# A change to a kernel

A Trainium2 kernel in Tile for eight cores. Each change is traced through the code before it is run; then its result is given, and at the end why.

## The inputs

From the reference program:

~~~python
kernel_name = 'mk_macaron_d1_jaxref_r4_055775'
_drawn_inputs = setup_float32
def setup_float32(seed: int=0):
    np.random.seed(seed)
    _w = jnp.asarray
    def _L0_attn_setup():
        import jax, jax.numpy as jnp
        import numpy as np
        D_MODEL = 256
        D_STATE = 16
        D_CONV = 4
        EXPAND = 2
        D_INNER = D_MODEL * EXPAND
        B_SZ = 2
        SEQ = 1024
        key = jax.random.key(0)
        ks = jax.random.split(key, 11)
        rn = lambda i, shape, scale=1.0: jax.random.normal(ks[i], shape, jnp.float32) * scale
        return {'x': rn(0, (B_SZ, SEQ, D_MODEL)), 'W_in': rn(1, (D_MODEL, D_INNER), D_MODEL ** (-0.5)), 'b_in': rn(2, (D_INNER,), 0.01), 'conv_w': rn(3, (D_INNER, 1, D_CONV), 0.1), 'conv_b': rn(4, (D_INNER,), 0.01), 'A': rn(5, (D_STATE, D_STATE), 0.1), 'Bp': rn(6, (D_STATE,)), 'Cp': rn(7, (D_STATE,)), 'Dp': rn(8, (1,)), 'W_out': rn(9, (D_INNER, D_MODEL), D_INNER ** (-0.5)), 'b_out': rn(10, (D_MODEL,), 0.01)}
    _L0_attn_in = _L0_attn_setup()
    def _L0_ffn_setup():
        import jax, jax.numpy as jnp
        import numpy as np
        B, S, H, F, E = (1, 512, 256, 512, 8)
        def _swiglu(x, wg, wu, wd):
            return jax.nn.silu(x @ wg.T) * (x @ wu.T) @ wd.T
        key = jax.random.key(0)
        ks = jax.random.split(key, 8)
        sc = 1.0 / np.sqrt(H)
        scf = 1.0 / np.sqrt(F)
        return {'hidden_states': jax.random.normal(ks[0], (B, S, H), jnp.float32), 'gate_w': jax.random.normal(ks[1], (E, H), jnp.float32) * sc, 'shared_gate': jax.random.normal(ks[2], (F, H), jnp.float32) * sc, 'shared_up': jax.random.normal(ks[3], (F, H), jnp.float32) * sc, 'shared_down': jax.random.normal(ks[4], (H, F), jnp.float32) * scf, 'r_gate': jax.random.normal(ks[5], (E, F, H), jnp.float32) * sc, 'r_up': jax.random.normal(ks[6], (E, F, H), jnp.float32) * sc, 'r_down': jax.random.normal(ks[7], (E, H, F), jnp.float32) * scf}
    _L0_ffn_in = _L0_ffn_setup()
    _d = {'L0_attn_x': _L0_attn_in['x'], 'L0_attn_W_in': _L0_attn_in['W_in'], 'L0_attn_b_in': _L0_attn_in['b_in'], 'L0_attn_conv_w': _L0_attn_in['conv_w'], 'L0_attn_conv_b': _L0_attn_in['conv_b'], 'L0_attn_A': _L0_attn_in['A'], 'L0_attn_Bp': _L0_attn_in['Bp'], 'L0_attn_Cp': _L0_attn_in['Cp'], 'L0_attn_Dp': _L0_attn_in['Dp'], 'L0_attn_W_out': _L0_attn_in['W_out'], 'L0_attn_b_out': _L0_attn_in['b_out'], 'L0_ffn_gate_w': _L0_ffn_in['gate_w'], 'L0_ffn_shared_gate': _L0_ffn_in['shared_gate'], 'L0_ffn_shared_up': _L0_ffn_in['shared_up'], 'L0_ffn_shared_down': _L0_ffn_in['shared_down'], 'L0_ffn_r_gate': _L0_ffn_in['r_gate'], 'L0_ffn_r_up': _L0_ffn_in['r_up'], 'L0_ffn_r_down': _L0_ffn_in['r_down']}
    _x0 = _d['L0_attn_x']
    _d['L0_attn_x'] = jax.random.normal(jax.random.fold_in(jax.random.key(0), 1), (2, 2048, 256), dtype=_x0.dtype)
    del _x0
    return _d
def setup_float32(seed=0):
    import zlib
    import numpy as np
    out = dict(_drawn_inputs(seed))
    spreads = {}
    factors = {'L0_attn_b_in': 5.005, 'L0_attn_b_out': 4.562}
    for name, (base, spread) in spreads.items():
        noise = np.random.default_rng([zlib.crc32(name.encode()), seed]).standard_normal(out[name].shape)
        drawn = base * np.exp(spread * noise) if base else spread * noise
        out[name] = jnp.asarray(drawn.astype(out[name].dtype))
    for name, factor in factors.items():
        out[name] = (out[name] * factor).astype(out[name].dtype)
    return out
def setup_inputs():
    return {k: jnp.asarray(v).astype(jnp.bfloat16) for k, v in setup_float32(0).items()}
~~~

## The kernel

This version passes the check below.

~~~python
import numpy as np
from concourse import bass, mybir
from concourse.alu_op_type import AluOpType as ALU
from concourse.libnrt import PhysicalAddress, get_dma_mask_from_physical, logical_to_physical_core_id
F32 = mybir.dt.float32
BF = mybir.dt.bfloat16
F16 = mybir.dt.float16
BF_NP = mybir.dt.np(BF)
ACTF = mybir.ActivationFunctionType
AX = mybir.AxisListType
ALLCORES = ("core_a", "core_b", "hbm")
CAP = 32
def input_shard_spec():
    return {
        "L0_attn_x": ("core_a", ("core_b", "hbm"), None),
        "L0_ffn_r_gate": (ALLCORES, None, None),
        "L0_ffn_r_up": (ALLCORES, None, None),
        "L0_ffn_r_down": (ALLCORES, None, None),
    }
def _tables():
    sel = np.zeros((8, 16, 384), np.float32)
    sel1 = np.zeros((8, 128, 8), np.float32)
    for me in range(8):
        q = me % 4
        for d in (1, 2, 3):
            if q - d >= 0:
                for i in range(16):
                    sel[me, i, (d - 1) * 128 + (me - d) * 16 + i] = 1.0
            sel1[me, :, 3 + d] = 1.0 if q >= d else 0.0
        if q >= 1:
            for j in range(3):
                sel1[me, (me - 1) * 16 + j, j] = 1.0
    cf = np.zeros((128, 64), np.float32)
    p = np.arange(128)
    cf[:, 0] = 128 * (p // 16) + p % 16
    cf[:, 1] = cf[:, 0] + 16
    cf[:, 8:16] = 8 - np.arange(8)
    cf[:, 16:20] = -0.5
    cf[0:16, 32:48] = np.eye(16)
    cb = np.zeros((128, 416), np.float32)
    cb[:, 0:128] = np.eye(128)
    cb[:, 128:256] = np.triu(np.ones((128, 128)), 1)
    cb[:, 256:384] = 1.0
    cb[:, 384:416] = np.tile(128.0 * np.arange(8), 4)[None, :]
    cb = cb.astype(BF_NP)
    ch = np.zeros((128, 384), np.float16)
    ch[:, 0:256] = 128 * (np.arange(256) // 32) + np.arange(256) % 32
    ch[:, 256:384] = np.eye(128)
    u16 = lambda a: np.ascontiguousarray(a).view(np.uint16)
    t1 = np.concatenate([u16(cb[:, 0:128]), u16(cf)], axis=1)
    t2 = np.concatenate([u16(cb[:, 128:416]), u16(ch)], axis=1)
    return sel, sel1, t1, t2
def kernel(tc, ins, outs):
    nc = tc.nc
    x = ins["L0_attn_x"]
    out = outs[0]
    groups = [list(range(8))]
    sel_np, sel1_np, t1_np, t2_np = _tables()
    sel_d = nc.inline_tensor(sel_np, "sel_tab")
    sel1_d = nc.inline_tensor(sel1_np, "sel1_tab")
    t1_d = nc.inline_tensor(t1_np, "tab1")
    t2_d = nc.inline_tensor(t2_np, "tab2")
    idf_d = nc.inline_tensor(np.eye(128, dtype=np.float32), "idf_tab")
    scr = nc.dram_tensor("kscr", [128 * 640], BF)
    with (
        tc.sbuf_pool(name="per", bufs=1) as per,
        tc.sbuf_pool(name="wk", bufs=2) as wk,
        tc.psum_pool(name="ps", bufs=6) as psp,
        tc.psum_pool(name="pset", bufs=2) as pset,
    ):
        def psum(shape, dt=F32):
            return psp.tile(shape, dt, tag="ps", name="ps")
        def psum_s(shape, dt=F32):
            return pset.tile(shape, dt, tag="pset", name="pset")
        pid = nc.sync.partition_id()
        gw = per.tile([8, 256], BF, name="gw")
        nc.scalar.dma_start(gw[:], ins["L0_ffn_gate_w"][:, :])
        x0b = per.tile([128, 4, 256], BF, name="x0b")
        nc.sync.dma_start(x0b[:], x[0].rearrange("(i p) d -> p i d", p=128))
        tab1 = per.tile([128, 256], mybir.dt.uint16, name="tab1")
        nc.scalar.dma_start(tab1[:], t1_d[:, :])
        A0 = per.tile([16, 16], BF, name="A0")
        nc.sync.dma_start(A0[:], ins["L0_attn_A"][:, :])
        bc = per.tile([16, 2], BF, name="bc")
        nc.scalar.dma_start(bc[:, 0:1], ins["L0_attn_Bp"][:].unsqueeze(1))
        nc.sync.dma_start(bc[:, 1:2], ins["L0_attn_Cp"][:].unsqueeze(1))
        allo = per.tile([128, 2, 8, 512], BF, name="allo")
        nc.vector.memset(allo[:, 0], 0.0)
        nc.gpsimd.memset(allo[:, 1], 0.0)
        nat = {}
        def load_nat(nm, src, p_tiles, free, eng):
            t = per.tile([128, p_tiles, free], BF, name=nm)
            eng.dma_start(t[:], src.rearrange("(t p) f -> p t f", p=128))
            nat[nm] = t
        nc.scalar.preload_act_table_set("silu_and_others")
        load_nat("sg", ins["L0_ffn_shared_gate"][:], 4, 256, nc.scalar)
        load_nat("su", ins["L0_ffn_shared_up"][:], 4, 256, nc.sync)
        tab2 = per.tile([128, 672], mybir.dt.uint16, name="tab2")
        nc.scalar.dma_start(tab2[:], t2_d[:, :])
        load_nat("ng", ins["L0_ffn_r_gate"][0], 4, 256, nc.scalar)
        load_nat("nu", ins["L0_ffn_r_up"][0], 4, 256, nc.sync)
        load_nat("nd", ins["L0_ffn_r_down"][0], 2, 512, nc.scalar)
        load_nat("sd", ins["L0_ffn_shared_down"][:], 2, 512, nc.sync)
        load_nat("win", ins["L0_attn_W_in"][:], 2, 512, nc.sync)
        load_nat("wout", ins["L0_attn_W_out"][:], 4, 256, nc.sync)
        dp = per.tile([1, 512], BF, name="dp")
        nc.gpsimd.memset(dp[:, 1:512], 0.0)
        nc.sync.dma_start(dp[:, 0:1], ins["L0_attn_Dp"][:].unsqueeze(0))
        selt = per.tile([16, 384], F32, name="selt")
        nc.sync.dma_start(selt[:], sel_d[bass.ds(pid, 1)].rearrange("a i f -> (a i) f"))
        sel1t = per.tile([128, 8], F32, name="sel1t")
        nc.sync.dma_start(sel1t[:], sel1_d[bass.ds(pid, 1)].rearrange("a i f -> (a i) f"))
        idf = per.tile([128, 128], F32, name="idf")
        nc.sync.dma_start(idf[:], idf_d[:, :])
        cw = per.tile([128, 4, 4], BF, name="cw")
        nc.sync.dma_start(cw[:], ins["L0_attn_conv_w"][:].rearrange("(t p) o j -> p t (o j)", p=128))
        rows = per.tile([1, 256], BF, name="rows")
        nc.sync.dma_start(rows[:], ins["L0_attn_b_out"][:].unsqueeze(0))
        bor = rows[:]
        boc = per.tile([128, 2], BF, name="boc")
        cb = per.tile([128, 2, 4], BF, name="cb")
        with nc.allow_non_contiguous_dma(reason="small"):
            nc.sync.dma_start(cb[:, 0, :], ins["L0_attn_conv_b"][:].rearrange("(t p) -> p t", p=128))
            nc.sync.dma_start(cb[:, 1, :], ins["L0_attn_b_in"][:].rearrange("(t p) -> p t", p=128))
            nc.sync.dma_start(boc[:], ins["L0_attn_b_out"][:].rearrange("(t p) -> p t", p=128))
        ident = tab1[:, 0:128].bitcast(BF)
        cf = tab1[:, 128:256].bitcast(F32)
        cbt = tab2[:, 0:288].bitcast(BF)
        ch16 = tab2[:, 288:672].bitcast(F16)
        tri = cbt[:, 0:128]
        ones_b = cbt[:, 128:256]
        e128 = cbt[0:1, 256:288]
        iota = ch16[:, 0:256]
        ident16 = ch16[:, 256:384]
        tg = cf[:, 0:2]
        w8 = cf[:, 8:16]
        id16f = cf[0:16, 32:48]
        gsum = per.tile([8, 1], F32, name="gsum")
        nc.vector.reduce_sum(gsum[:], gw[:], AX.X)
        nc.vector.tensor_scalar(gsum[:], gsum[:], 1.0 / 256, None, ALU.mult)
        gwc = per.tile([8, 256], F32, name="gwc")
        nc.vector.tensor_scalar(gwc[:], gw[:], gsum[:], None, ALU.subtract)
        xr0 = per.tile([128, 2, 512], BF, name="xr0")
        for h in range(2):
            ps = psum([128, 2, 256], BF)
            for j in range(2):
                for k in range(2):
                    nc.tensor.transpose(ps[:, k, j * 128:(j + 1) * 128], x0b[:, 2 * h + j, k * 128:(k + 1) * 128], ident)
            (nc.vector.tensor_copy if h else nc.scalar.copy)(xr0[:, :, h * 256:(h + 1) * 256], ps[:])
        gps = psum([128, 2, 8])
        for k in range(2):
            nc.tensor.matmul(gps[:, k, :], gwc[:, k * 128:(k + 1) * 128], id16f[0:8, 0:8], start=True, stop=True)
        gwf = per.tile([128, 2, 8], F32, name="gwf")
        nc.vector.tensor_copy(gwf[:], gps[:])
        gwh = per.tile([128, 2, 16], BF, name="gwh")
        nc.vector.tensor_copy(gwh[:, :, 0:8], gwf[:])
        nc.vector.tensor_sub(gwh[:, :, 8:16], gwf[:], gwh[:, :, 0:8])
        def transpose_w(dst, src, src_tiles, free, eng):
            n = free // 128
            ps = psum([128, n, src_tiles * 128], BF)
            for t in range(src_tiles):
                for k in range(n):
                    nc.tensor.transpose(ps[:, k, t * 128:(t + 1) * 128], src[:, t, k * 128:(k + 1) * 128], ident)
            if eng is nc.scalar:
                nc.scalar.copy(dst, ps[:])
            else:
                nc.vector.tensor_copy(dst, ps[:])
        WG = per.tile([128, 2, 512], BF, name="WG")
        WU = per.tile([128, 2, 512], BF, name="WU")
        WD = per.tile([128, 4, 256], BF, name="WD")
        SG = per.tile([128, 2, 512], BF, name="SG")
        SU = per.tile([128, 2, 512], BF, name="SU")
        SD = per.tile([128, 4, 256], BF, name="SD")
        def stats(src, tiles):
            n = len(tiles)
            st = wk.tile([128, n, 6], F32, name="st%d" % n)
            mv = wk.tile([128, n, 2], F32, name="mv%d" % n)
            for j, i in enumerate(tiles):
                nc.vector.bn_stats(st[:, j, :], src(i))
                nc.vector.bn_aggr(mv[:, j, :], st[:, j, :])
            ve = wk.tile([128, n], F32, name="ve%d" % n)
            nc.vector.tensor_scalar(ve[:], mv[:, :, 1], 1e-5, None, ALU.add)
            rstd = wk.tile([128, n], F32, name="rstd%d" % n)
            nc.gpsimd.tensor_tensor(rstd[:], ve[:], cf[:, 16:16 + n], ALU.pow)
            return mv, rstd
        class Ffn:
            pass
        def ffn_state(tag):
            f = Ffn()
            f.tag = tag
            f.xh = wk.tile([128, 4, 256], BF, name="xh")
            f.xT = wk.tile([128, 2, 512], BF, name="xT")
            f.PT = wk.tile([128, 2, 4, 128], BF, name="PT", bufs=1)
            f.xr = []
            return f
        def normalise(f, src, tiles, mv, rstd, pool=False):
            n = len(tiles)
            nmr = wk.tile([128, n], F32, name="nmr%d" % n)
            nc.vector.scalar_tensor_tensor(nmr[:], mv[:, :, 0], -1.0, rstd[:], ALU.mult, ALU.mult)
            for j, i in enumerate(tiles):
                if i % 2 and pool:
                    nc.gpsimd.tensor_scalar(f.xh[:, i, :], src(i), rstd[:, j:j + 1], nmr[:, j:j + 1], ALU.mult, ALU.add)
                elif i % 2:
                    nc.scalar.activation(f.xh[:, i, :], src(i), ACTF.Identity, bias=nmr[:, j:j + 1], scale=rstd[:, j:j + 1])
                else:
                    nc.vector.tensor_scalar(f.xh[:, i, :], src(i), rstd[:, j:j + 1], nmr[:, j:j + 1], ALU.mult, ALU.add)
        def transposed(f, tiles):
            for h in range(tiles[0] // 2, tiles[-1] // 2 + 1):
                ps = psum([128, 2, 256], BF)
                for j in range(2):
                    for k in range(2):
                        nc.tensor.transpose(ps[:, k, j * 128:(j + 1) * 128], f.xh[:, 2 * h + j, k * 128:(k + 1) * 128], ident)
                nc.scalar.copy(f.xT[:, :, h * 256:(h + 1) * 256], ps[:])
        def route(tiles, lg, rstd):
            n = len(tiles)
            T_ = lambda nm, shape, dt=F32: wk.tile([128, *shape], dt, name="%s%d" % (nm, n))
            lgs = T_("lgs", [n, 8])
            nc.vector.reduce_sum(lgs[:], lg[:].rearrange("p n (two e) -> p n e two", two=2), AX.X)
            mx = T_("mx", [n])
            nc.vector.reduce_max(mx[:], lgs[:], AX.X)
            eq = T_("eq", [n, 8])
            nc.vector.tensor_tensor(eq[:], lgs[:], mx[:].unsqueeze(2).to_broadcast([128, n, 8]), ALU.is_equal)
            nc.vector.tensor_mul(eq[:], eq[:], w8.unsqueeze(1).to_broadcast([128, n, 8]))
            m2 = T_("m2", [n])
            nc.vector.reduce_max(m2[:], eq[:], AX.X)
            oh = T_("oh", [n, 8], BF)
            nc.vector.tensor_tensor(oh[:], eq[:], m2[:].unsqueeze(2).to_broadcast([128, n, 8]), ALU.is_equal)
            rk = psum([128, n * 8])
            nc.tensor.matmul(rk[:], ones_b[0:1, :], e128[:, 0:n * 8], start=True, stop=False)
            nc.tensor.matmul(rk[:], tri, oh[:].rearrange("p i e -> p (i e)"), start=False, stop=True)
            mr = T_("mr", [n])
            nc.vector.tensor_mul(mr[:], mx[:], rstd[:])
            sc = T_("sc", [n])
            nc.scalar.activation(sc[:], mr[:], ACTF.Tanh, scale=0.5)
            nc.vector.tensor_scalar(sc[:], sc[:], 0.5, 0.5, ALU.mult, ALU.add)
            t1 = T_("t1", [n, 8])
            nc.vector.tensor_mul(t1[:], rk[:].rearrange("p (i e) -> p i e", e=8), oh[:])
            pos = T_("pos", [n])
            nc.vector.reduce_sum(pos[:], t1[:], AX.X)
            return pos, sc
        def dispatch(f, tiles, pos, sc):
            for j0 in range(0, len(tiles), 2):
                h = tiles[j0] // 2
                P = wk.tile([128, 2, 256], BF, name="P")
                for j in range(2):
                    nc.vector.tensor_scalar(P[:, j, :], iota, pos[:, j0 + j:j0 + j + 1], sc[:, j0 + j:j0 + j + 1], ALU.is_equal, ALU.mult)
                xs = wk.tile([128, 8, 2, 2, 32], BF, name="xs")
                for k in range(2):
                    dps = psum([128, 2, 256])
                    for j in range(2):
                        nc.tensor.matmul(dps[:, j, :], f.xh[:, 2 * h + j, k * 128:(k + 1) * 128], P[:, j, :], start=True, stop=True)
                    o = xs[:, :, k]
                    s = dps[:].rearrange("p j (e s) -> p e j s", e=8)
                    if k:
                        nc.vector.tensor_copy(o, s)
                    else:
                        nc.scalar.copy(o, s)
                r = wk.tile([128, 8, 128], BF, name="xr")
                f.xr.append(r)
                with tc.collective(replica_groups=groups, shared_outs=[r[:]], sems=1, stream="x%d" % h) as cc:
                    inc = cc.remote_dma_broadcast_einops(r[:], xs[:].rearrange("p e k j s -> p e (k j s)"), remote_sem=cc.sems[0],
                                                         rearrange="R p S f -> S p R f")
                    cc.wait_inc(cc.sems[0], inc, acquire=[r[:]])
        def onehots(f, tiles, pos):
            n = len(tiles)
            posb = wk.tile([128, n, 128], F16, name="posb%d" % n)
            nc.scalar.copy(posb[:], pos[:].unsqueeze(2).to_broadcast([128, n, 128]))
            pb = psum([128, n, 128])
            for j in range(n):
                nc.tensor.matmul(pb[:, j, :], posb[:, j, :], ident16, start=True, stop=True)
            for sh in range(2):
                nc.vector.tensor_scalar(f.PT[:, sh, tiles[0]:tiles[-1] + 1, :], pb[:], tg[:, sh:sh + 1], None, ALU.is_equal)
        def ffn_body(f, emit, mid=None):
            hs = wk.tile([128, 4, 512], BF, name="hs", bufs=1)
            hE = [wk.tile([128, 4, 512], BF, name="hE%d" % h, bufs=1) for h in range(2)]
            def gated(G, U_, rhs, dst, fi):
                fs = slice(fi * 128, (fi + 1) * 128)
                g = psum([128, 512])
                u = psum([128, 512])
                for W, o in ((G, g), (U_, u)):
                    for k in range(2):
                        nc.tensor.matmul(o[:], W[:, k, fs], rhs(k), start=k == 0, stop=k == 1)
                sg = wk.tile([128, 512], BF, name="sg")
                nc.scalar.activation(sg[:], g[:], ACTF.Silu)
                nc.vector.tensor_mul(dst, sg[:], u[:])
            def xview(h):
                v = f.xr[h][:].rearrange("p c (k t s) -> p k t c s", k=2, t=4)
                return lambda k: v[:, k]
            for fi in range(4):
                gated(SG, SU, lambda k: f.xT[:, k, :], hs[:, fi, :], fi)
            if mid is not None:
                mid()
            yr = []
            def down(h):
                ys = wk.tile([128, 4, 256], BF, name="ys")
                for tp in range(2):
                    y = psum([128, 2, 256])
                    for tt in range(2):
                        t = tp * 2 + tt
                        for fi in range(4):
                            nc.tensor.matmul(y[:, tt, :], hE[h][:, fi, t * 128:(t + 1) * 128], WD[:, fi, :], start=fi == 0, stop=fi == 3)
                    nc.scalar.copy(ys[:, tp * 2:tp * 2 + 2, :], y[:])
                r = wk.tile([128, 4, 256], BF, name="yr")
                yr.append(r)
                with tc.collective(replica_groups=groups, shared_outs=[r[:]], sems=1, stream="y%d" % h) as cc:
                    inc = cc.remote_dma_broadcast_einops(r[:], ys[:], remote_sem=cc.sems[0], rearrange="R (S p) t f -> S (R p) t f")
                    cc.wait_inc(cc.sems[0], inc, acquire=[r[:]])
            accs = {}
            def shared_down(h):
                a = psum([128, 2, 256])
                accs[h] = a
                for j in range(2):
                    i = 2 * h + j
                    for fi in range(4):
                        nc.tensor.matmul(a[:, j, :], hs[:, fi, i * 128:(i + 1) * 128], SD[:, fi, :],
                                         start=fi == 0 and j == 0, stop=False, skip_group_check=True)
            def combine(h):
                for j in range(2):
                    i = 2 * h + j
                    for sh in range(2):
                        nc.tensor.matmul(accs[h][:, j, :], f.PT[:, sh, i, :], yr[h][:, j * 2 + sh, :],
                                         start=False, stop=sh == 1, skip_group_check=True)
                emit(h, accs[h])
            for fi in range(4):
                gated(WG, WU, xview(0), hE[0][:, fi, :], fi)
            gated(WG, WU, xview(1), hE[1][:, 0, :], 0)
            down(0)
            for fi in range(1, 4):
                gated(WG, WU, xview(1), hE[1][:, fi, :], fi)
            shared_down(0)
            combine(0)
            down(1)
            shared_down(1)
            combine(1)
        RQ = per.tile([16, 520], F32, name="RQ")
        RL, Q = RQ[:, 0:128], RQ[:, 128:256]
        RLb = per.tile([16, 516], BF, name="RLb")
        RLl = per.tile([16, 512], BF, name="RLl")
        pw = {}
        pw[1] = per.tile([16, 32], F32, name="PP1")
        nc.scalar.activation(pw[1][:, 0:16], A0[:], ACTF.Tanh)
        tps = psum_s([16, 16])
        nc.tensor.matmul(tps[:], pw[1][:, 0:16], id16f, start=True, stop=True)
        nc.vector.tensor_copy(pw[1][:, 16:32], tps[:])
        nc.vector.tensor_copy(RL[:, 0:1], bc[:, 1:2])
        nc.vector.tensor_copy(Q[:, 127:128], bc[:, 0:1])
        def power(a, b):
            np_ = psum_s([16, 32])
            nc.tensor.matmul(np_[:, 0:16], pw[a][:, 16:32], pw[b][:, 0:16], start=True, stop=True)
            nc.tensor.matmul(np_[:, 16:32], pw[b][:, 0:16], pw[a][:, 16:32], start=True, stop=True)
            pw[a + b] = per.tile([16, 32], F32, name="PP%d" % (a + b))
            nc.vector.tensor_copy(pw[a + b][:], np_[:])
        def doubling(m):
            power(m, m)
            r = psum_s([16, 2, 64])
            nc.tensor.matmul(r[:, 0, 0:m], pw[m][:, 0:16], RL[:, 0:m], start=True, stop=True)
            nc.tensor.matmul(r[:, 1, 0:m], pw[m][:, 16:32], Q[:, 128 - m:128], start=True, stop=True)
            gap = 256 - 3 * m
            nc.vector.tensor_copy(RQ[:, m:m + 2 * gap].rearrange("p (two x) -> p two x", two=2)[:, :, 0:m] if True
                                  else bass.AP(RQ.tensor, RQ[:, m:m + 1].offset, [[512, 16], [gap, 2], [1, m]]), r[:, :, 0:m])
        f1 = ffn_state("a")
        all4 = [0, 1, 2, 3]
        src0 = lambda i: x0b[:, i, :]
        mv, rstd = stats(src0, all4)
        lg = psum([128, 4, 16])
        for i in range(4):
            for k in range(2):
                nc.tensor.matmul(lg[:, i, :], xr0[:, k, i * 128:(i + 1) * 128], gwh[:, k, :], start=k == 0, stop=k == 1)
        pos, sc = route(all4, lg, rstd)
        transpose_w(SG[:], nat["sg"], 4, 256, nc.scalar)
        transpose_w(SU[:], nat["su"], 4, 256, nc.scalar)
        normalise(f1, src0, all4, mv, rstd, True)
        transposed(f1, all4)
        transpose_w(WG[:], nat["ng"], 4, 256, nc.scalar)
        dispatch(f1, all4, pos, sc)
        for m in (1, 2, 4, 8, 16, 32, 64):
            doubling(m)
        power(128, 128)
        power(256, 128)
        power(256, 256)
        power(512, 512)
        transpose_w(WU[:], nat["nu"], 4, 256, nc.scalar)
        transpose_w(WD[:], nat["nd"], 2, 512, nc.vector)
        transpose_w(SD[:], nat["sd"], 2, 512, nc.scalar)
        rl = psum_s([16, 512])
        nc.tensor.matmul(rl[:, 0:128], id16f, RL, start=True, stop=True)
        for m in (128, 256, 384):
            nc.tensor.matmul(rl[:, m:m + 128], pw[m][:, 0:16], RL, start=True, stop=True)
        nc.scalar.copy(RLb[:, 0:512], rl[:])
        nc.vector.tensor_sub(RLl[:], rl[:], RLb[:, 0:512])
        r = psum_s([16, 8])
        nc.tensor.matmul(r[:, 0:1], pw[512][:, 0:16], RL[:, 0:1], start=True, stop=True)
        nc.vector.tensor_copy(RLb[:, 512:513], r[:, 0:1])
        bpb = per.tile([16, 128], BF, name="bpb")
        nc.vector.tensor_copy(bpb[:], bc[:, 0:1].to_broadcast([16, 128]))
        kps = psum_s([128, 512])
        nc.tensor.matmul(kps[:], bpb[:], RLb[:, 0:512], start=True, stop=False)
        nc.tensor.matmul(kps[:], ones_b[0:1, :], dp[:], start=False, stop=False)
        nc.tensor.matmul(kps[:], bpb[:], RLl[:], start=False, stop=True)
        kb = per.tile([128, 640], BF, name="kb")
        nc.gpsimd.memset(kb[:, 0:128], 0.0)
        nc.scalar.copy(kb[:, 128:640], kps[:])
        nc.sync.dma_start(scr[:].rearrange("(p f) -> p f", p=128), kb[:])
        T = per.tile([128, 512], BF, name="T")
        skew = bass.AP(scr, 128, [[639, 128], [1, 512]])
        nc.sync.dma_start(T[:], skew)
        PW = per.tile([128, 4, 48], BF, name="PW")
        nc.vector.memset(PW[:], 0.0)
        qT = psum_s([128, 4, 16])
        for c in range(4):
            rhs = pw[128 * (3 - c)][:, 16:32] if c < 3 else id16f
            nc.tensor.matmul(qT[:, c, :], Q, rhs, start=True, stop=True)
            nc.vector.tensor_copy(PW[:, c, 32:35], T[:, 509 - 128 * c:512 - 128 * c])
        nc.vector.tensor_copy(PW[:, :, 0:16], qT[:])
        hs3 = per.tile([16, 4], F32, name="hs3")
        r = psum_s([16, 8])
        for c in range(4):
            nc.tensor.matmul(r[:, 0:1], PW[:, c, 0:16], ones_b[:, 0:1], start=c == 0, stop=c == 3)
        nc.vector.tensor_copy(hs3[:, 0:1], r[:, 0:1])
        for d in range(2):
            r = psum_s([16, 8])
            nc.tensor.matmul(r[:, 0:1], pw[512][:, 16:32], hs3[:, d:d + 1], start=True, stop=True)
            nc.vector.tensor_copy(hs3[:, d + 1:d + 2], r[:, 0:1])
        hm = per.tile([16, 2, 3], F32, name="hm")
        nc.vector.memset(hm[:], 0.0)
        nc.vector.tensor_mul(hm[:, 0, :], hs3[:, 0:3], sel1t[0:16, 4:7])
        nc.vector.tensor_mul(hm[:, 1, 0:2], hs3[:, 0:2], sel1t[0:16, 5:7])
        hq = per.tile([16, 2], F32, name="hq")
        nc.vector.reduce_sum(hq[:], hm[:], AX.X)
        hqb = per.tile([16, 2, 128], BF, name="hqb")
        nc.vector.tensor_copy(hqb[:], hq[:].unsqueeze(2).to_broadcast([16, 2, 128]))
        Sb = per.tile([128, 515], BF, name="Sb")
        sps = psum_s([128, 512])
        for c in range(4):
            nc.tensor.matmul(sps[:, c * 128:512], ones_b, T[:, 0:512 - c * 128], start=c == 0, stop=False, skip_group_check=True)
        nc.tensor.matmul(sps[:], hqb[:, 0, :], RLb[:, 1:513], start=False, stop=True, skip_group_check=True)
        nc.scalar.copy(Sb[:, 3:515], sps[:])
        sp2 = psum_s([128, 4])
        for c in range(4):
            nc.tensor.matmul(sp2[:, 0:3], ones_b, T[:, 509 - c * 128:512 - c * 128], start=c == 0, stop=False)
        nc.tensor.matmul(sp2[:, 0:3], hqb[:, 1, :], RLb[:, 510:513], start=False, stop=True)
        nc.vector.tensor_scalar(Sb[:, 0:3], sp2[:, 0:3], sel1t[:, 4:5], None, ALU.mult)
        M0 = per.tile([128, 515], BF, name="M0")
        w0p = psum_s([16, 2, 128])
        for d in range(3):
            lhs = (id16f, pw[512][:, 16:32], pw[1024][:, 16:32])[d]
            nc.tensor.matmul(w0p[:, 0, :], lhs, selt[:, d * 128:(d + 1) * 128], start=d == 0, stop=d == 2)
        for d in range(2):
            lhs = (id16f, pw[512][:, 16:32])[d]
            nc.tensor.matmul(w0p[:, 1, :], lhs, selt[:, (d + 1) * 128:(d + 2) * 128], start=d == 0, stop=d == 1)
        W0 = per.tile([16, 2, 128], BF, name="W0")
        nc.vector.tensor_copy(W0[:], w0p[:])
        M0 = per.tile([128, 515], BF, name="M0")
        mps = psum_s([128, 512])
        nc.tensor.matmul(mps[:], W0[:, 0, :], RLb[:, 1:513], start=True, stop=True)
        nc.scalar.copy(M0[:, 3:515], mps[:])
        mp2 = psum_s([128, 4])
        nc.tensor.matmul(mp2[:, 0:3], W0[:, 1, :], RLb[:, 510:513], start=True, stop=True)
        nc.vector.tensor_copy(M0[:, 0:3], mp2[:, 0:3])
        sel1b = per.tile([128, 4], BF, name="sel1b")
        nc.vector.tensor_copy(sel1b[:, 0:3], sel1t[:, 0:3])
        bo128 = per.tile([128, 256], BF, name="bo128")
        nc.gpsimd.memset(bo128[:], 0.0)
        nc.gpsimd.tensor_copy(bo128[0:1, :], bor)
        WoG = per.tile([128, 4, 16], BF, name="WoG")
        bog = per.tile([128, 16], BF, name="bog")
        nc.gpsimd.memset(bog[:], 0.0)
        def router_out():
            wops = psum([128, 2, 512], BF)
            for t in range(4):
                for k in range(2):
                    nc.tensor.transpose(wops[:, k, t * 128:(t + 1) * 128], nat["wout"][:, t, k * 128:(k + 1) * 128], ident)
            WoT = per.tile([128, 2, 512], BF, name="WoT")
            nc.scalar.copy(WoT[:], wops[:])
            wg_ps = psum_s([128, 4, 16])
            for t in range(4):
                for k in range(2):
                    nc.tensor.matmul(wg_ps[:, t, :], WoT[:, k, t * 128:(t + 1) * 128], gwh[:, k, :], start=k == 0, stop=k == 1)
            wgf = per.tile([128, 4, 8], F32, name="wgf")
            nc.vector.reduce_sum(wgf[:], wg_ps[:].rearrange("p n (two e) -> p n e two", two=2), AX.X)
            nc.vector.tensor_copy(WoG[:, :, 0:8], wgf[:])
            nc.vector.tensor_sub(WoG[:, :, 8:16], wgf[:], WoG[:, :, 0:8])
            bog_ps = psum_s([1, 16])
            for k in range(2):
                nc.tensor.matmul(bog_ps[:], boc[:, k:k + 1], gwh[:, k, :], start=k == 0, stop=k == 1)
            bgf = per.tile([1, 8], F32, name="bgf")
            nc.vector.reduce_sum(bgf[:], bog_ps[:].rearrange("p (two e) -> p e two", two=2), AX.X)
            nc.vector.tensor_copy(bog[0:1, 0:8], bgf[:])
            nc.vector.tensor_sub(bog[0:1, 8:16], bgf[:], bog[0:1, 0:8])
        x1 = per.tile([128, 4, 256], F32, name="x1")
        def emit1(h, a):
            for j in range(2):
                nc.vector.scalar_tensor_tensor(x1[:, 2 * h + j, :], a[:, j, :], 0.5, x0b[:, 2 * h + j, :], ALU.mult, ALU.add)
        def mid1():
            onehots(f1, all4, pos)
            router_out()
        ffn_body(f1, emit1, mid1)
        dg = per.tile([128, 4, 6, 128], BF, name="dg")
        cwf = per.tile([128, 4, 6], F32, name="cwf")
        nc.vector.tensor_copy(cwf[:, :, 0:4], cw[:])
        nc.vector.tensor_copy(cwf[:, :, 4:6], cb[:].rearrange("p two t -> p t two"))
        for t in range(4):
            for j in (5, 0, 1, 2, 3, 4):
                nc.gpsimd.tensor_scalar(dg[:, t, j, :], ident, cwf[:, t, j:j + 1], None, ALU.mult)
        xc = wk.tile([128, 4, 256], BF, name="xh")
        xl = per.tile([128, 4, 256], BF, name="xl")
        xT = wk.tile([128, 2, 512], BF, name="xT")
        xlT = per.tile([128, 2, 512], BF, name="xlT")
        U = per.tile([128, 4, 512], BF, name="U")
        mean1 = per.tile([128, 4], F32, name="mean1")
        for h in range(2):
            mv, rstd = stats(lambda i: x1[:, i, :], [2 * h, 2 * h + 1])
            nc.vector.tensor_copy(mean1[:, 2 * h:2 * h + 2], mv[:, :, 0])
            ps = psum([128, 2, 256], BF)
            for j in range(2):
                i = 2 * h + j
                nc.vector.tensor_scalar(xc[:, i, :], x1[:, i, :], mv[:, j, 0:1], None, ALU.subtract)
                for k in range(2):
                    nc.tensor.transpose(ps[:, k, j * 128:(j + 1) * 128], xc[:, i, k * 128:(k + 1) * 128], ident)
            nc.scalar.copy(xT[:, :, h * 256:(h + 1) * 256], ps[:])
            for j in range(2):
                i = 2 * h + j
                ups = psum([128, 512])
                for k in range(2):
                    nc.tensor.matmul(ups[:], xT[:, k, i * 128:(i + 1) * 128], nat["win"][:, k, :], start=k == 0, stop=k == 1)
                if j:
                    nc.vector.tensor_scalar(U[:, i, :], ups[:], rstd[:, j:j + 1], None, ALU.mult)
                else:
                    nc.scalar.activation(U[:, i, :], ups[:], ACTF.Copy, scale=rstd[:, j:j + 1])
        pps = psum_s([48, 512])
        for c in range(4):
            nc.tensor.matmul(pps[:], PW[:, c, :], U[:, c, :], start=c == 0, stop=c == 3)
        pay = per.tile([16, 2, 512], BF, name="pay")
        nc.vector.tensor_copy(pay[:, 0, :], pps[0:16, :])
        nc.scalar.copy(pay[:, 1, :], pps[32:48, :])
        E = per.tile([128, 2, 512], BF, name="E")
        with tc.collective(replica_groups=groups, shared_outs=[E[:]], sems=1, stream="st") as cc:
            (recv,) = cc.sems
            inc = cc.remote_dma_broadcast_einops(E[:], pay[:], remote_sem=recv, repeat="R p a f -> S (R p) a f")
            cc.wait_inc(recv, inc, acquire=[E[:]])
        zp = {}
        for hh in range(2):
            for tp in range(2):
                z = psum([128, 2, 256])
                zp[hh, tp] = z
                for tt in range(2):
                    t = 2 * tp + tt
                    for c in range(2 * hh + 2):
                        lo = max(0, c * 128 - hh * 256)
                        d0 = hh * 256 + lo - c * 128
                        nc.tensor.matmul(z[:, tt, lo:256], U[:, c, t * 128:(t + 1) * 128], T[:, d0:d0 + 256 - lo],
                                         start=c == 0 and tt == 0, stop=False, skip_group_check=True)
                    nc.tensor.matmul(z[:, tt, :], dg[:, t, 5, :], Sb[:, 3 + hh * 256:259 + hh * 256],
                                     start=False, stop=False, skip_group_check=True)
        for i in range(4):
            nc.vector.scalar_tensor_tensor(xl[:, i, :], x1[:, i, :], mean1[:, i:i + 1], xc[:, i, :], ALU.subtract, ALU.subtract)
        for h in range(2):
            ps = psum([128, 2, 256], BF)
            for j in range(2):
                for k in range(2):
                    nc.tensor.transpose(ps[:, k, j * 128:(j + 1) * 128], xl[:, 2 * h + j, k * 128:(k + 1) * 128], ident)
            nc.scalar.copy(xlT[:, :, h * 256:(h + 1) * 256], ps[:])
        zsb = per.tile([128, 4, 515], BF, name="zsb")
        yT = per.tile([128, 4, 512], BF, name="yT")
        zh = psum_s([128, 4, 4])
        for t in range(4):
            ts_ = slice(t * 128, (t + 1) * 128)
            nc.tensor.matmul(zh[:, t, 0:3], dg[:, t, 5, :], Sb[:, 0:3], start=True, stop=False)
            nc.tensor.matmul(zh[:, t, 0:3], E[:, 0, ts_], M0[:, 0:3], start=False, stop=False)
            nc.tensor.matmul(zh[:, t, 0:3], E[:, 1, ts_], sel1b[:, 0:3], start=False, stop=True)
        nc.vector.tensor_copy(zsb[:, :, 0:3], zh[:, :, 0:3])
        for hh in range(2):
            hc = slice(3 + hh * 256, 259 + hh * 256)
            for t in range(4):
                nc.tensor.matmul(zp[hh, t // 2][:, t % 2, :], E[:, 0, t * 128:(t + 1) * 128], M0[:, hc], start=False, stop=True, skip_group_check=True)
            for tp in range(2):
                (nc.scalar.copy if tp else nc.vector.tensor_copy)(zsb[:, 2 * tp:2 * tp + 2, hc], zp[hh, tp][:])
        x2 = per.tile([128, 4, 256], F32, name="x2")
        f2 = ffn_state("b")
        lgs2, ops2 = [], []
        for hh in range(2):
            lg = psum_s([128, 2, 16])
            lgs2.append(lg)
            for j in range(2):
                sl = slice((2 * hh + j) * 128, (2 * hh + j + 1) * 128)
                for k in range(2):
                    nc.tensor.matmul(lg[:, j, :], xT[:, k, sl], gwh[:, k, :], start=j == 0 and k == 0, stop=False, skip_group_check=True)
                for k in range(2):
                    nc.tensor.matmul(lg[:, j, 0:8], xlT[:, k, sl], gwh[:, k, 0:8], start=False, stop=False, skip_group_check=True)
                nc.tensor.matmul(lg[:, j, :], ones_b, bog[:], start=False, stop=False, skip_group_check=True)
        def conv(hh):
            for tp in range(2):
                yp = psum([128, 2, 256])
                for tt in range(2):
                    t = 2 * tp + tt
                    for j in range(4):
                        nc.tensor.matmul(yp[:, tt, :], dg[:, t, j, :], zsb[:, t, hh * 256 + j:hh * 256 + j + 256], start=j == 0, stop=False)
                    nc.tensor.matmul(yp[:, tt, :], dg[:, t, 4, :], Sb[:, 3 + hh * 256:259 + hh * 256], start=False, stop=True)
                nc.scalar.activation(yT[:, 2 * tp:2 * tp + 2, hh * 256:(hh + 1) * 256], yp[:], ACTF.Silu)
        def project(hh):
            lg = lgs2[hh]
            for j in range(2):
                i = 2 * hh + j
                for t in range(4):
                    nc.tensor.matmul(lg[:, j, :], yT[:, t, i * 128:(i + 1) * 128], WoG[:, t, :], start=False, stop=t == 3, skip_group_check=True)
            op = psum([128, 2, 256])
            ops2.append(op)
            for j in range(2):
                i = 2 * hh + j
                nc.tensor.matmul(op[:, j, :], ident, xc[:, i, :], start=True, stop=False)
                nc.tensor.matmul(op[:, j, :], ident, xl[:, i, :], start=False, stop=False)
                nc.tensor.matmul(op[:, j, :], ones_b, bo128[:], start=False, stop=False)
                for t in range(4):
                    nc.tensor.matmul(op[:, j, :], yT[:, t, i * 128:(i + 1) * 128], nat["wout"][:, t, :], start=False, stop=t == 3)
        def front2(hh):
            tiles = [2 * hh, 2 * hh + 1]
            src2 = lambda i: ops2[hh][:, i % 2, :]
            mv, rstd = stats(src2, tiles)
            pos, sc = route(tiles, lgs2[hh], rstd)
            normalise(f2, src2, tiles, mv, rstd)
            for i in tiles:
                nc.scalar.activation(x2[:, i, :], src2(i), ACTF.Identity, bias=mean1[:, i:i + 1])
            dispatch(f2, tiles, pos, sc)
            transposed(f2, tiles)
            return tiles, pos
        conv(0)
        project(0)
        conv(1)
        fr0 = front2(0)
        project(1)
        fr1 = front2(1)
        def mid2():
            onehots(f2, *fr0)
            onehots(f2, *fr1)
        fin = per.tile([128, 4, 256], BF, name="fin")
        def emit2(h, a):
            hs_ = slice(2 * h, 2 * h + 2)
            nc.vector.scalar_tensor_tensor(fin[:, hs_, :], a[:], 0.5, x2[:, hs_, :], ALU.mult, ALU.add)
        def emit_out(h):
            with tc.collective(replica_groups=groups, shared_outs=[allo[:, h]], sems=1, stream="out%d" % h) as cc:
                for arm in tc.SwitchCoreId([mybir.EngineType.Pool]):
                    rank = arm.logical % 8
                    phys = [logical_to_physical_core_id(arm.logical - rank + r, arm.node_id_4, trn_type="TRN2") for r in range(8)]
                    to = PhysicalAddress.from_phys(phys[0], node_id=arm.node_id_4)
                    masks = [get_dma_mask_from_physical(p, phys[0]) for p in phys]
                    cc.remote_dma(allo[:, h, rank, :], fin[:, 2 * h:2 * h + 2, :].rearrange("p i d -> p (i d)"), remote_sem=cc.sems[0],
                                  pid=to.pnc, routing_id=to.rid, dma_engine_mask=masks[rank])
                    if rank == 0:
                        cc.wait_inc(cc.sems[0], sum(bin(m).count("1") for m in masks), acquire=[allo[:, h]])
            ov_ = out[:].rearrange("b s d -> (b s) d").rearrange("(r i p) d -> p r i d", r=8, p=128)
            for j in range(2):
                nc.sync.dma_start(ov_[:, :, 2 * h + j, :], allo[:, h, :, j * 256:(j + 1) * 256])
        def emit2h(h, a):
            emit2(h, a)
            emit_out(h)
        ffn_body(f2, emit2h, mid2)
~~~

## The check

Each version is built for the chip and then run in the instruction-level simulator with its race detector on. The run must end, and the outputs must be finite and agree with the reference within bounds. A version can fail by a data race, a semaphore race, a deadlock, NaN or inf, wrong values, a read of memory that it has not written, or a refusal by the build. The simulator fills memory that was never written with NaN and refuses most reads of bytes that still belong to an earlier tile. Tile gives a tile its slot at its first write; tiles of one tag take their slots in the order in which the code first writes them, while other ready work may be reordered; a deadlock over slots is found when the kernel is built. The race detector takes semaphore waits and drains, with what follows from them, as order. Queue order serves between TensorE's matmuls and transposes, except in the row-tile case below; on another engine it does not order a compute instruction's write after an earlier compute instruction's read, whatever the distance. It also counts as data races, when nothing orders them, two engines on one PSUM bank and 32-partition quadrant, reads included; two matmuls from different row tiles of one tiling mode into one bank and quadrant; and two Pool instructions in which different Q7 cores both read or both write the same 16 partitions, the cores being counted from each operand's start partition. A wait on an engine's compute instruction covers its earlier compute instructions. Most reads of SBUF or PSUM bytes last written under another tensor's name are refused, padding included.

## Change 1, to the kernel above

~~~diff
--- before.py
+++ after.py
@@ -85,8 +85,6 @@
         nc.scalar.dma_start(bc[:, 0:1], ins["L0_attn_Bp"][:].unsqueeze(1))
         nc.sync.dma_start(bc[:, 1:2], ins["L0_attn_Cp"][:].unsqueeze(1))
         allo = per.tile([128, 2, 8, 512], BF, name="allo")
-        nc.vector.memset(allo[:, 0], 0.0)
-        nc.gpsimd.memset(allo[:, 1], 0.0)
         nat = {}
         def load_nat(nm, src, p_tiles, free, eng):
             t = per.tile([128, p_tiles, free], BF, name=nm)
@@ -637,8 +635,9 @@
             hs_ = slice(2 * h, 2 * h + 2)
             nc.vector.scalar_tensor_tensor(fin[:, hs_, :], a[:], 0.5, x2[:, hs_, :], ALU.mult, ALU.add)
         def emit_out(h):
+            ov_ = out[:].rearrange("b s d -> (b s) d").rearrange("(r i p) d -> p r i d", r=8, p=128)
             with tc.collective(replica_groups=groups, shared_outs=[allo[:, h]], sems=1, stream="out%d" % h) as cc:
-                for arm in tc.SwitchCoreId([mybir.EngineType.Pool]):
+                for arm in tc.SwitchCoreId([mybir.EngineType.Pool, mybir.EngineType.SP]):
                     rank = arm.logical % 8
                     phys = [logical_to_physical_core_id(arm.logical - rank + r, arm.node_id_4, trn_type="TRN2") for r in range(8)]
                     to = PhysicalAddress.from_phys(phys[0], node_id=arm.node_id_4)
@@ -647,9 +646,8 @@
                                   pid=to.pnc, routing_id=to.rid, dma_engine_mask=masks[rank])
                     if rank == 0:
                         cc.wait_inc(cc.sems[0], sum(bin(m).count("1") for m in masks), acquire=[allo[:, h]])
-            ov_ = out[:].rearrange("b s d -> (b s) d").rearrange("(r i p) d -> p r i d", r=8, p=128)
-            for j in range(2):
-                nc.sync.dma_start(ov_[:, :, 2 * h + j, :], allo[:, h, :, j * 256:(j + 1) * 256])
+                        for j in range(2):
+                            nc.sync.dma_start(ov_[:, :, 2 * h + j, :], allo[:, h, :, j * 256:(j + 1) * 256])
         def emit2h(h, a):
             emit2(h, a)
             emit_out(h)
~~~

### Trace

1. The hunks, in order.
   - Hunk 1 drops the two memsets on `allo` (bf16, [128, 2, 8, 512], 16 KiB per partition, pool `per`, one slot).
   - Hunk 2 moves the `ov_` view above the collective and adds `mybir.EngineType.SP` to the `SwitchCoreId` list.
   - Hunk 3 moves the two stores into `if rank == 0:`, after `cc.wait_inc`. They touch `allo`, `out`, the collective's one semaphore and the SP queue.

2. Who writes `allo` now? Only `cc.remote_dma(allo[:, h, rank, :], fin[:, 2 * h:2 * h + 2, :]...)`. Each arm targets `to = PhysicalAddress.from_phys(phys[0], ...)`, so all eight cores write into the core of rank 0.
   - Rank 0 fills `allo[:, h, 0, :]`, rank 3 fills slot 3, rank 7 fills slot 7.
   - Each piece is 2 x 256 = 512 elements, the full last dimension. For h = 0 and h = 1 the eight pieces cover all of `allo[:, h]` on rank 0, with no gap.

3. Does anyone read `allo` where it was never written? On ranks 1 to 7 nothing lands in the local `allo`. The old stores ran there unconditionally and needed the memset zeros. The new stores stand under `if rank == 0:`, so those ranks issue no read. The removed memsets and the removed reads match.

4. Does `allo` still get its slot before the remote data arrives? Its first write is now under `shared_outs=[allo[:, h]]`. The tiles `r` in `dispatch` and `down`, and `E`, are likewise written first by a remote transfer under `shared_outs`. `allo` is alone under its name in a bufs=1 pool, so no older tile has to be released for it.

5. Did the memsets carry an order? They ran at the start on Vector and Pool, and the collective had to order them before remote writes. Without them, no local writer precedes the remote pieces. The two halves use separate streams, "out0" and "out1", and disjoint bytes.

6. Can the store overtake the arrival? The wait counts `sum(bin(m).count("1") for m in masks)`, the sum over all eight senders, each using `masks[rank]`. That total is met only when every sender's engines have reported. `acquire=[allo[:, h]]` makes the wait the producer of the bytes, and the following `nc.sync.dma_start` reads the same bytes.
   - If the wait sits on Pool, the SP store needs a cross-engine edge. Both engines are now in the switch, and dependency tracking draws the edge from the acquire to the read. Listing SP is what gives the SP queue this arm.

7. Is the store legal? SBUF to DRAM, bf16 on both sides, from SP: a plain HWDGE copy. For j = 0 it reads [128, 8, 256] from columns 0 to 255 and for j = 1 columns 256 to 511. `ov_[:, :, 2 * h + j, :]` is [128, 8, 256]: 4096 rows = 8 x 4 x 128. Per engine there are 8 partitions x 8 runs = 64 data descriptors, far below 65,535.

8. Can the switch hang? Rank 0 waits for out0 inside its arm. Each sender needs `fin` half 0, which follows `combine(0)`, and that needs only "y0" data. `down(1)` is written after `emit_out(0)` on every core, so no sender of out0 needs rank 0's y1. SP has no load left to issue by then: its table and weight loads and the `scr` round trip come earlier in code. For h = 1 nothing follows.

9. Semaphore balance between arms: only rank 0's arm raises the store's completion. The old arm already differed by `wait_inc`. How the switch evens out ticks over arms is not printed.

10. What of `out` on ranks 1 to 7? It is no longer written there; earlier those cores stored zeros from the memset `allo`. Zeros cannot agree with the reference, so the passing version shows that the compared full result is rank 0's, unless outputs are combined over cores. The lines deciding that are left out.

11. Weighing: no certain fault appears. The riskiest new access is the SP read of `allo[:, h]` inside the arm, closed by `cc.wait_inc(..., acquire=[allo[:, h]])` over the full count. Residual risks are the unwritten outputs on other ranks and the DMA inside one arm. The forecast is a pass.

Verdict before the run: it passes the check (chance of passing: 69 in 100).

### Result

The version passed the check.

## Why change 1 passed

A near version read memory that it had not written, or went out of bounds:

~~~text
concourse.bass_interp.WorkerFailure: Worker process crashed during simulation: 2 (exit code 1), 3 (exit code 1), 4 (exit code 1), 6 (exit code 1), 7 (exit code 1), 8 (exit code 1)
Worker 2 raised RuntimeError: Attempt to read data for sbuf tensor allo_119 (id: 11) accessed memory that's uninitialized
(The other workers' errors are in this exception's `raised`, and on stderr.)
~~~

From that version to this one:

~~~diff
--- before.py
+++ after.py
@@ -636,6 +636,7 @@
             nc.vector.scalar_tensor_tensor(fin[:, hs_, :], a[:], 0.5, x2[:, hs_, :], ALU.mult, ALU.add)
         def emit_out(h):
+            ov_ = out[:].rearrange("b s d -> (b s) d").rearrange("(r i p) d -> p r i d", r=8, p=128)
             with tc.collective(replica_groups=groups, shared_outs=[allo[:, h]], sems=1, stream="out%d" % h) as cc:
-                for arm in tc.SwitchCoreId([mybir.EngineType.Pool]):
+                for arm in tc.SwitchCoreId([mybir.EngineType.Pool, mybir.EngineType.SP]):
                     rank = arm.logical % 8
                     phys = [logical_to_physical_core_id(arm.logical - rank + r, arm.node_id_4, trn_type="TRN2") for r in range(8)]
@@ -646,7 +647,6 @@
                     if rank == 0:
                         cc.wait_inc(cc.sems[0], sum(bin(m).count("1") for m in masks), acquire=[allo[:, h]])
-            ov_ = out[:].rearrange("b s d -> (b s) d").rearrange("(r i p) d -> p r i d", r=8, p=128)
-            for j in range(2):
-                nc.sync.dma_start(ov_[:, :, 2 * h + j, :], allo[:, h, :, j * 256:(j + 1) * 256])
+                        for j in range(2):
+                            nc.sync.dma_start(ov_[:, :, 2 * h + j, :], allo[:, h, :, j * 256:(j + 1) * 256])
         def emit2h(h, a):
             emit2(h, a)
~~~

With the memsets gone, `allo` is filled only by `cc.remote_dma(allo[:, h, rank, :], ...)`, and every arm aims at `phys[0]`. So only rank 0's copy ever holds data; the easiest break is any other core reading its own `allo`. The line that prevents it is `if rank == 0:`, under which both `nc.sync.dma_start(ov_[:, :, 2 * h + j, :], ...)` now stand.

The near version kept those stores after the join, on every core. Its message, worker 2 reading "sbuf tensor allo_119" that is "uninitialized", is that read on a core that receives nothing; six workers are listed as crashed.

On rank 0 the stores read `allo[:, h]`, which is in `acquire=`. By default a `wait_inc` executes nothing itself; it makes this core's later reads of those bytes wait for the announced count. Inside the arm that is the arm's own count, the sum of mask bits over eight senders. The eight slots of 512 elements cover `allo[:, h]`, so nothing unwritten is read. `mybir.EngineType.SP` in the switch list gives the SP stores their place in the arm.

The deciding rule, that an unwritten read is refused, comes from the check and the message.

On a chip. No chip run of this version is shown, and a pass in the simulator leaves that open.

The trace in hindsight. The forecast was right. Steps 2, 3 and 6 decided it: all pieces go to rank 0, the reads stand only there, and the acquire orders them.

Step 6's "If the wait sits on Pool" is an unneeded supposition: by default `wait_inc` executes nothing, and the stores themselves wait for the count.

Step 8's "Rank 0 waits for out0 inside its arm" holds only for the stores of `allo`, which stand in that arm on SP and wait there for the count; the declaration itself holds no engine.

Step 9 left totals over arms open; arms may announce different totals, and the join pads the others.

Step 10 rested on left-out lines about `out`; the pass settles that unwritten outputs on the other ranks are accepted here. Step 4 leaned on sibling tiles; the pass settles that no local write is needed.

To carry over. When a fill is removed from a buffer that remote writes fill on one core only, check that every read of it stands under the same core condition, behind the acquire of the full count.
